# A change to a kernel

A Trainium2 kernel in raw Bass. Each change is traced through the code before it is run; then its result is given, and at the end why.

## The inputs

From the reference program:

~~~python
kernel_name = 'mk_dlrm_tower_d1_rec_r8_a5f555'
~~~

The reference program's inputs, by name, type and shape:

~~~text
dense_ctx: float32 [2048, 16]
ids: int32 [2048, 32]
tbl_0: float32 [1000, 64]
tbl_1: float32 [125000, 64]
tbl_2: float32 [1250, 64]
tbl_3: float32 [12500, 64]
tbl_4: float32 [12500, 64]
tbl_5: float32 [1250, 64]
tbl_6: float32 [1000, 64]
tbl_7: float32 [1000, 64]
tbl_8: float32 [12500, 64]
tbl_9: float32 [12500, 64]
tbl_10: float32 [125000, 64]
tbl_11: float32 [12500, 64]
tbl_12: float32 [125000, 64]
tbl_13: float32 [12500, 64]
tbl_14: float32 [1250, 64]
tbl_15: float32 [1000, 64]
tbl_16: float32 [1250, 64]
tbl_17: float32 [1250, 64]
tbl_18: float32 [12500, 64]
tbl_19: float32 [1000, 64]
tbl_20: float32 [12500, 64]
tbl_21: float32 [1000, 64]
tbl_22: float32 [1000, 64]
tbl_23: float32 [1000, 64]
tbl_24: float32 [1000, 64]
tbl_25: float32 [1000, 64]
tbl_26: float32 [1250, 64]
tbl_27: float32 [1250, 64]
tbl_28: float32 [1000, 64]
tbl_29: float32 [1000, 64]
tbl_30: float32 [1000, 64]
tbl_31: float32 [1000, 64]
W_top1: float32 [544, 512]
b_top1: float32 [512]
W_top2: float32 [512, 256]
b_top2: float32 [256]
W_top3: float32 [256, 1]
L0_rec_kernels: float32 [496, 64, 64]
~~~

## The kernel

This version passes the check below.

~~~python
import concourse.bass as bass
from concourse import mybir
from contextlib import ExitStack
P = 128
BATCH, FIELDS, DIM = 2048, 32, 64
DENSE = 16
N1, N2 = 512, 256
COUPLES = FIELDS // 2
TILE = 512
WIDTHS = [128, 384, 512, 512, 512]
TILES = len(WIDTHS)
GATHER_SLOTS = 8
XT_SLOTS = 20
FIRST_EXTRA = XT_SLOTS
EXTRAS = 4
Y_SLOTS = 3
GROUP_SLOTS = [4] * TILES
PROD_SLOTS = 8
SPLIT_WIDTH = 256
SETS = COUPLES // 4
QUADRANTS = 4
STRIPS = 32
J1, J2 = N1 // P, N2 // P
K_CHUNKS = [2, 4, 8, 8, 8, 8, 8, 8, 8, 8, 8, 8, 8, 8, 8, 8, 6]
def steps_of_tile():
    steps = []
    for k in range(COUPLES):
        if k == COUPLES - 1:
            steps += [("inner", SETS - 1, n) for n in range(3)]
        steps += [("pair", k, m) for m in range(k - k % 2)]
        if k % 4 == 0 and k:
            steps += [("inner", k // 4 - 1, n) for n in range(3)]
    return steps
def inner_units(s, n):
    a, b, c, d, e, f, g, h = range(8 * s, 8 * s + 8)
    return [((a, (c, d)), (h, (e, f))),
            ((c, (b, d)), (f, (e, g))),
            ((g, (e, h)), (b, (a, d)))][n]
def units_of(step):
    kind, k, m = step
    if kind == "pair":
        return (2 * k, (2 * m, 2 * m + 1)), (2 * k + 1, (2 * m, 2 * m + 1))
    return inner_units(k, m)
STEPS = steps_of_tile()
N_STEPS = len(STEPS)
UNITS = 2 * N_STEPS
CHUNK_STEPS = 2 * STRIPS
CHUNKS = -(-N_STEPS // CHUNK_STEPS)
PAIRS = FIELDS * (FIELDS - 1) // 2
assert sum(WIDTHS) == BATCH and 4 * UNITS // 2 >= PAIRS and sum(K_CHUNKS) == N_STEPS
def step_at(*step):
    return STEPS.index(step)
def k_chunk(d):
    c = 0
    while d >= sum(K_CHUNKS[:c + 1]):
        c += 1
    return c
def pack(t):
    return TILE // WIDTHS[t]
def step_columns(t):
    return 32 if WIDTHS[t] >= SPLIT_WIDTH else P
def groups(t):
    size = GROUP_SLOTS[t] * pack(t)
    return list(range(0, N_STEPS, size)) + [N_STEPS]
def group_number(t, d):
    return sum(len(groups(before)) - 1 for before in range(t)) + d // (GROUP_SLOTS[t] * pack(t))
def ends_chunk(t, g):
    end = groups(t)[g + 1]
    return end == N_STEPS or end % CHUNK_STEPS == 0
assert all(P % pack(t) == 0 and N_STEPS % pack(t) == 0 and CHUNK_STEPS % (GROUP_SLOTS[t] * pack(t)) == 0
           for t in range(TILES))
def unit_place(u):
    r = u % (QUADRANTS * STRIPS)
    return r % QUADRANTS, r // QUADRANTS
def last_step_of_couple(k):
    out = 0
    for d, (kind, a, b) in enumerate(STEPS):
        if kind == "pair" and k in (a, b) or kind == "inner" and a == k // 4:
            out = d
    return out
def first_step_of_couple(k):
    return min(d for d, (kind, a, _) in enumerate(STEPS) if kind == "pair" and a >= k)
def rowsets(t):
    return WIDTHS[t] // P
def first_block(t):
    return sum(WIDTHS[:t]) // P
def visits_ahead(t):
    return {1: [(0, 112), (2, 116)], 2: [(0, 100), (2, 112)]}.get(t, [(0, 84), (2, 100), (4, 116)])
def visits(t):
    early = {1: [(4, 4), (6, 14), (8, 26), (10, 44)], 2: [(4, 2), (6, 12), (8, 24), (10, 40)]}
    return early.get(t, [(6, 8), (8, 20), (10, 36)]) + [(12, 56), (14, 72)]
def mlp_steps(t):
    return (4, 4, 8, 12) if t == 1 else (4, 12, 20, 28)
def first_tile_work():
    work = {d: [] for d in range(N_STEPS)}
    p = pack(0)
    for k in range(COUPLES):
        d = first_step_of_couple(k)
        d = d if k <= 8 else d - 3 if k < COUPLES - 1 else step_at("inner", SETS - 1, 0) - 9
        work[d // p * p].append(("couple", 0, k))
    for s, d in enumerate((first_step_of_couple(4), step_at("inner", 1, 0) - 6, step_at("inner", 2, 0) - 8,
                           step_at("inner", SETS - 1, 0) - 7)):
        work[d // p * p].append(("extra", 0, s))
    for k, d in visits_ahead(1):
        work[d].append(("couples", 1, k))
    work[108].append(("fields", 0, 0))
    return work
def later_tile_work(t):
    work = {d: [] for d in range(N_STEPS)}
    p = pack(t)
    for d, what in zip(mlp_steps(t), (("mlp1", t - 1, 0), ("mlp1", t - 1, 1), ("mlp2", t - 1, 0), ("mlp3", t - 1, 0))):
        work[d].append(what)
    for k, d in visits(t):
        work[d // p * p].append(("couples", t, k))
    work[76].append(("fields", t, 0))
    if t + 1 < TILES:
        for k, d in visits_ahead(t + 1):
            work[d // p * p].append(("couples", t + 1, k))
    work[0].append(("extra", t, 0))
    for s in range(1, SETS):
        work[(step_at("inner", s - 1, 2) + 10) // p * p].append(("extra", t, s))
    return work
def plan(t):
    work = first_tile_work() if t == 0 else later_tile_work(t)
    order = []
    for d in range(N_STEPS):
        order += work[d]
        order.append(("step", t, d))
        if d + 1 in groups(t):
            g = groups(t).index(d + 1) - 1
            if g > 0:
                order.append(("sum", t, g - 1))
            elif t > 0:
                order.append(("sum", t - 1, len(groups(t - 1)) - 2))
    if t == TILES - 1:
        order.append(("sum", t, len(groups(t)) - 2))
        order += [("mlp1", t, 0), ("mlp1", t, 1), ("mlp2", t, 0), ("mlp3", t, 0)]
    return order
PLAN = [what for t in range(TILES) for what in plan(t)]
Y_ORDER = [what for what in PLAN if what[0] not in ("sum", "extra") and (what[0] != "step" or what[2] % pack(what[1]) == 0)]
Y_USES = {what: u for u, what in enumerate(Y_ORDER)}
def runs_of(t):
    runs, d = [], 0
    while d < N_STEPS:
        (kind, k, m), n = STEPS[d], 1
        if d % pack(t) < pack(t) - 1 and kind == "pair" and STEPS[d + 1] == ("pair", k, m + 1):
            n = 1 + (slot_of(t, m + 1) == slot_of(t, m) + 1)
        runs.append((d, n))
        d += n
    return runs
def y_use(kind, t, n):
    return Y_USES[(kind, t, n // pack(t) * pack(t) if kind == "step" else n)]
def copy_use(t, k):
    for what in [("couple", t, k)] + [("couples", t, k), ("couples", t, k - 1)]:
        if what in Y_USES:
            return Y_USES[what]
def act_uses_through(u):
    return sum(what[0] != "step" for what in Y_ORDER[:u + 1])
def copied(t, k):
    return act_uses_through(copy_use(t, k))
GATHER_LEAD = 56
STEPS_BEFORE = {}
_steps = 0
for _what in PLAN:
    STEPS_BEFORE[_what] = _steps
    _steps += _what[0] == "step"
FULL_STEPS = [0]
for _t in range(TILES):
    for _d in range(N_STEPS):
        FULL_STEPS.append(FULL_STEPS[-1] + WIDTHS[_t] / TILE)
def steps_before_gather(t, k, i):
    what = Y_ORDER[copy_use(t, k)]
    goal = FULL_STEPS[STEPS_BEFORE[what]] - GATHER_LEAD + i + 2 * rowsets(t) * (k - what[2])
    return sum(done <= goal for done in FULL_STEPS) - 1 if goal > 0 else 0
def slot_of(t, k):
    return (COUPLES * t + k) % XT_SLOTS
def slots_of(t, step):
    kind, k, m = step
    if kind == "pair":
        return slot_of(t, m), slot_of(t, m)
    return [(slot_of(t, 4 * k + 1), slot_of(t, 4 * k + 2)),
            (FIRST_EXTRA, FIRST_EXTRA + 2), (FIRST_EXTRA + 1, FIRST_EXTRA + 3)][m]
def tower_program(nc, dense, ids, tables, pair_k, w1, w1z, b1, w2, b2, w3, out):
    f32, i32 = mybir.dt.float32, mybir.dt.int32
    ACT = mybir.ActivationFunctionType
    ALU = mybir.AluOpType
    with ExitStack() as ctx:
        def sb(name, shape, dt=f32):
            return ctx.enter_context(nc.sbuf_tensor(name, shape, dt))
        def bank(name, shape):
            return ctx.enter_context(nc.psum_tensor(name, shape, f32))
        def sem(name):
            return ctx.enter_context(nc.semaphore(name))
        kw = sb("kw", [P, N_STEPS, P])
        xt = sb("xt", [P, XT_SLOTS + EXTRAS, TILE])
        prod = sb("prod", [P, PROD_SLOTS, 2 * TILE])
        rows = sb("rows", [P, GATHER_SLOTS, TILE // P, 2, DIM])
        h_in = sb("h_in", [P, CHUNKS, 2, TILE])
        z_rows = sb("z_rows", [P, TILE // P, 2, DIM])
        z_in = sb("z_in", [P, TILE])
        h1 = sb("h1", [P, J1, TILE])
        h2 = sb("h2", [P, J2, TILE])
        w1_sb = sb("w1_sb", [P, CHUNKS, 2, N1])
        w1z_sb = sb("w1z_sb", [P, N1])
        w2_sb = sb("w2_sb", [P, J1, N2])
        w3_sb = sb("w3_sb", [P, J2])
        b1_sb = sb("b1_sb", [P, J1])
        b2_sb = sb("b2_sb", [P, J2])
        ids_sb = sb("ids_sb", [P, BATCH // P, FIELDS], i32)
        ident = sb("ident", [P, P])
        ones_strip = sb("ones_strip", [P, 63])
        y_banks = [bank(f"y{i}", [P, 2, TILE]) for i in range(Y_SLOTS)]
        accs = bank("accs", [P, 2, TILE])
        first_ids_loaded = sem("first_ids_loaded")
        ids_loaded = sem("ids_loaded")
        ident_zeroed = sem("ident_zeroed")
        strip_zeroed = sem("strip_zeroed")
        consts_made = sem("consts_made")
        z_rows_zeroed = sem("z_rows_zeroed")
        k_loaded = [sem(f"k_loaded{c}") for c in range(len(K_CHUNKS))]
        gathered = [sem(f"gathered{s}") for s in range(GATHER_SLOTS)]
        extra_made = sem("extra_made")
        y_full = sem("y_full")
        y_read = sem("y_read")
        act_read = sem("act_read")
        half_read = sem("half_read")
        summed = sem("summed")
        acc_read = sem("acc_read")
        fields_summed = sem("fields_summed")
        fields_doubled = sem("fields_doubled")
        dense_loaded = sem("dense_loaded")
        small_loaded = sem("small_loaded")
        weights_loaded = sem("weights_loaded")
        out_stored = sem("out_stored")
        block = ctx.enter_context(nc.Block())
        def y_part(t, d, n=1):
            u, w, i = y_use("step", t, d), WIDTHS[t], d % pack(t)
            y = y_banks[u % Y_SLOTS][:, :, i * w:(i + n) * w]
            return y if n == 1 else y.rearrange("p h (s b) -> p s h b", s=n)
        def prod_part(t, d, n=1):
            w, i = WIDTHS[t], d % (GROUP_SLOTS[t] * pack(t))
            slot = PROD_SLOTS // 2 * (group_number(t, d) % 2) + i // pack(t)
            first = i % pack(t) * 2 * w
            part = prod[:, slot, first:first + 2 * n * w]
            return part.rearrange("p (h b) -> p h b", h=2) if n == 1 else part.rearrange("p (s h b) -> p s h b", s=n, h=2)
        def couple(t, k):
            return COUPLES * t + k
        def rows_in(n):
            return sum(16 * 2 * rowsets(m // COUPLES) for m in range(n % GATHER_SLOTS, n + 1, GATHER_SLOTS))
        @block.gpsimd
        def _(pool):
            pool.memset(ident[:], 0.0).then_inc(ident_zeroed, 1)
            pool.wait_ge(ident_zeroed, 1)
            pool.affine_select(out=ident[:], in_=ident[:], compare_op=ALU.not_equal, fill=1.0, base=0,
                               pattern=[[-1, P]], channel_multiplier=1).then_inc(consts_made, 1)
            pool.wait_ge(first_ids_loaded, 16)
            for t in range(TILES):
                if t == 1:
                    pool.wait_ge(ids_loaded, 16)
                for k in range(COUPLES):
                    n = couple(t, k)
                    s = n % GATHER_SLOTS
                    if n >= GATHER_SLOTS:
                        pool.wait_ge(y_full, copy_use(*divmod(n - GATHER_SLOTS, COUPLES)) + 1)
                        pool.wait_ge(fields_summed, n - GATHER_SLOTS + 1)
                    for h in range(2):
                        for c in range(rowsets(t)):
                            f = 2 * k + h
                            b = first_block(t) + c
                            steps = steps_before_gather(t, k, rowsets(t) * h + c) if t > 0 else 0
                            if steps > 0:
                                pool.wait_ge(y_read, steps)
                            pool.indirect_dma_start(
                                out=rows[:, s, c, h, :], out_offset=None, in_=tables[f],
                                in_offset=bass.IndirectOffsetOnAxis(ap=ids_sb[:, b, f:f + 1], axis=0)
                            ).then_inc(gathered[s], 16)
            for s in range(GATHER_SLOTS):
                pool.wait_ge(gathered[s], rows_in(COUPLES * TILES - GATHER_SLOTS + s))
        @block.sync
        def _(sp):
            sp.dma_start(ids_sb[:, 0:rowsets(0), :], ids[:, 0:rowsets(0), :]).then_inc(first_ids_loaded, 16)
            sp.dma_start(ids_sb[:, rowsets(0):, :], ids[:, rowsets(0):, :]).then_inc(ids_loaded, 16)
            first = 0
            for c, n in enumerate(K_CHUNKS):
                sp.dma_start(kw[:, first:first + n, :],
                             pair_k[:, first * P:(first + n) * P].rearrange("p (k e) -> p k e", e=P)
                             ).then_inc(k_loaded[c], 16)
                first += n
            sp.dma_start(b1_sb[:], b1).then_inc(small_loaded, 16)
            sp.dma_start(b2_sb[:], b2).then_inc(small_loaded, 16)
            sp.dma_start(w3_sb[:], w3).then_inc(small_loaded, 16)
            sp.dma_start(w1_sb[:], w1).then_inc(weights_loaded, 16)
            sp.dma_start(w1z_sb[:], w1z).then_inc(weights_loaded, 16)
            sp.dma_start(w2_sb[:], w2).then_inc(weights_loaded, 16)
            sp.wait_ge(z_rows_zeroed, 1)
            for t in range(TILES):
                if t > 0:
                    sp.wait_ge(y_full, y_use("fields", t - 1, 0) + 1)
                for half in range(2):
                    sp.dma_start(z_rows[:, 0:rowsets(t), half, FIELDS:FIELDS + DENSE],
                                 dense[:, first_block(t):first_block(t) + rowsets(t), :]).then_inc(dense_loaded, 16)
        @block.scalar
        def _(act):
            def copy_couples(t, k, count):
                u = copy_use(t, k)
                w = WIDTHS[t]
                act.wait_ge(y_full, u + 1)
                if couple(t, k) >= XT_SLOTS:
                    before, kb = divmod(couple(t, k) + count - 1 - XT_SLOTS, COUPLES)
                    act.wait_ge(y_read, N_STEPS * before + last_step_of_couple(kb) + 1)
                s = slot_of(t, k)
                nc.scalar.copy(xt[:, s:s + count, 0:w], y_banks[u % Y_SLOTS][:, 0:count, 0:w]).then_inc(act_read, 1)
            def make_extra(t, s):
                b, d, e = [slot_of(t, 4 * s + n) for n in range(3)]
                g = slot_of(t, 4 * s + 3)
                act.wait_ge(act_read, copied(t, 4 * s + 3))
                if s > 0:
                    act.wait_ge(y_read, N_STEPS * t + step_at("inner", s - 1, 2) + 1)
                elif t > 0:
                    act.wait_ge(y_read, N_STEPS * (t - 1) + step_at("inner", SETS - 1, 2) + 1)
                x0, x1, x2, x3 = range(FIRST_EXTRA, FIRST_EXTRA + EXTRAS)
                w = WIDTHS[t]
                nc.scalar.copy(xt[0:DIM, x0, 0:w], xt[DIM:P, b, 0:w]).then_inc(extra_made, 1)
                nc.scalar.copy(xt[0:DIM, x3, 0:w], xt[0:DIM, b, 0:w]).then_inc(extra_made, 1)
                nc.scalar.copy(xt[DIM:P, x0:x3 + 1:3, 0:w], xt[DIM:P, d:d + 1, 0:w].to_broadcast([DIM, 2, w])
                               ).then_inc(extra_made, 1)
                nc.scalar.copy(xt[0:DIM, x1:x2 + 1, 0:w], xt[0:DIM, e:e + 1, 0:w].to_broadcast([DIM, 2, w])
                               ).then_inc(extra_made, 1)
                nc.scalar.copy(xt[DIM:P, x2, 0:w], xt[0:DIM, g, 0:w]).then_inc(extra_made, 1)
                nc.scalar.copy(xt[DIM:P, x1, 0:w], xt[DIM:P, g, 0:w]).then_inc(extra_made, 1)
            def read_acc(t, c):
                act.wait_ge(summed, group_number(t, min(CHUNK_STEPS * (c + 1), N_STEPS) - 1) + 1)
                if t > 0:
                    act.wait_ge(y_full, y_use("mlp1", t - 1, 1) + 1)
                w = WIDTHS[t]
                nc.scalar.copy(h_in[:, c, :, 0:w], accs[:, :, 0:w]).then_inc(acc_read, 1)
            def read_fields(t):
                u = y_use("fields", t, 0)
                w = WIDTHS[t]
                act.wait_ge(y_full, u + 1)
                nc.scalar.copy(z_in[:, 0:w], y_banks[u % Y_SLOTS][:, 0, 0:w]).then_inc(act_read, 1)
            def read_mlp1(t, pair):
                u = y_use("mlp1", t, pair)
                w = WIDTHS[t]
                if t == 0 and pair == 0:
                    act.wait_ge(small_loaded, 48)
                elif pair == 0:
                    act.wait_ge(y_full, y_use("mlp2", t - 1, 0) + 1)
                    act.wait_ge(out_stored, 16 * t)
                act.wait_ge(y_full, u + 1)
                for h, done in enumerate((half_read, act_read)):
                    j = 2 * pair + h
                    nc.scalar.activation(h1[:, j, 0:w], y_banks[u % Y_SLOTS][:, h, 0:w], ACT.Relu,
                                         bias=b1_sb[:, j:j + 1]).then_inc(done, 1)
            def read_mlp2(t):
                u = y_use("mlp2", t, 0)
                w = WIDTHS[t]
                if t > 0:
                    act.wait_ge(y_full, y_use("mlp3", t - 1, 0) + 1)
                act.wait_ge(y_full, u + 1)
                for j, done in enumerate((half_read, act_read)):
                    nc.scalar.activation(h2[:, j, 0:w], y_banks[u % Y_SLOTS][:, j, 0:w], ACT.Relu,
                                         bias=b2_sb[:, j:j + 1]).then_inc(done, 1)
            def read_mlp3(t):
                u = y_use("mlp3", t, 0)
                w = WIDTHS[t]
                act.wait_ge(y_full, u + 1)
                nc.scalar.copy(h1[0:1, 0, 0:w], y_banks[u % Y_SLOTS][0:1, 0, 0:w]).then_inc(act_read, 1)
                act.wait_ge(act_read, act_uses_through(u))
                act.dma_start(out[0:1, P * first_block(t):P * first_block(t) + w], h1[0:1, 0, 0:w]
                              ).then_inc(out_stored, 16)
            for what, t, n in PLAN:
                if what == "couple":
                    copy_couples(t, n, 1)
                elif what == "couples":
                    copy_couples(t, n, 2)
                elif what == "extra":
                    make_extra(t, n)
                elif what == "sum" and ends_chunk(t, n):
                    read_acc(t, groups(t)[n] // CHUNK_STEPS)
                elif what == "fields":
                    read_fields(t)
                elif what == "mlp1":
                    read_mlp1(t, n)
                elif what == "mlp2":
                    read_mlp2(t)
                elif what == "mlp3":
                    read_mlp3(t)
            act.wait_ge(out_stored, 16 * TILES)
        @block.vector
        def _(dve):
            dve.memset(ones_strip[:], 0.0).then_inc(strip_zeroed, 1)
            dve.memset(z_rows[:], 0.0).then_inc(z_rows_zeroed, 1)
            dve.wait_ge(strip_zeroed, 1)
            dve.memset(ones_strip[:, STRIPS - 1:STRIPS], 1.0).then_inc(consts_made, 1)
            dve.wait_ge(z_rows_zeroed, 1)
            def field_sums(t, k):
                n = couple(t, k)
                dve.wait_ge(gathered[n % GATHER_SLOTS], rows_in(n))
                if k == 0 and t > 0:
                    dve.wait_ge(y_full, y_use("fields", t - 1, 0) + 1)
                nc.vector.reduce_sum(z_rows[:, 0:rowsets(t), 0, 2 * k:2 * k + 2],
                                     rows[:, n % GATHER_SLOTS, 0:rowsets(t), :, :], axis=mybir.AxisListType.X
                                     ).then_inc(fields_summed, 1)
                if k == COUPLES - 1:
                    dve.wait_ge(fields_summed, n + 1)
                    nc.vector.tensor_copy(z_rows[:, 0:rowsets(t), 1, 0:FIELDS], z_rows[:, 0:rowsets(t), 0, 0:FIELDS]
                                          ).then_inc(fields_doubled, 1)
            def multiply(t, d, n):
                g = group_number(t, d)
                w = WIDTHS[t]
                if d % pack(t) == 0:
                    dve.wait_ge(y_full, y_use("step", t, d) + 1)
                if g >= 2 and d in groups(t):
                    dve.wait_ge(summed, g - 1)
                if STEPS[d][0] == "inner" and STEPS[d][2] > 0:
                    dve.wait_ge(extra_made, 6 * (SETS * t + STEPS[d][1] + 1))
                m0, m1 = slots_of(t, STEPS[d])
                if n == 2:
                    x = xt[:, m0:m0 + 2, 0:w].rearrange("p s (h b) -> p s h b", h=1).to_broadcast([P, 2, 2, w])
                elif m0 == m1:
                    x = xt[:, m0:m0 + 1, 0:w].to_broadcast([P, 2, w])
                elif m0 < m1:
                    x = xt[:, m0:m1 + 1:m1 - m0, 0:w]
                nc.vector.tensor_tensor(prod_part(t, d, n), y_part(t, d, n), x, ALU.mult).then_inc(y_read, n)
            runs = [dict(runs_of(t)) for t in range(TILES)]
            for what, t, n in PLAN:
                if what == "couple":
                    field_sums(t, n)
                elif what == "couples":
                    for k in range(n, n + 2):
                        field_sums(t, k)
                elif what == "step" and n in runs[t]:
                    multiply(t, n, runs[t][n])
        @block.tensor
        def _(pe):
            def take_y(u):
                if u >= Y_SLOTS:
                    kind, t, d = Y_ORDER[u - Y_SLOTS]
                    if kind == "step":
                        pe.wait_ge(y_read, N_STEPS * t + d + pack(t))
                    else:
                        pe.wait_ge(act_read, act_uses_through(u - Y_SLOTS))
                return y_banks[u % Y_SLOTS]
            def transpose_couples(t, k, count):
                y = None
                for h in range(count):
                    n = couple(t, k + h)
                    s = n % GATHER_SLOTS
                    pe.wait_ge(gathered[s], rows_in(n))
                    if h == 0:
                        y = take_y(copy_use(t, k))
                    for c in range(rowsets(t)):
                        last = nc.tensor.transpose(y[:, h, P * c:P * c + P],
                                                   rows[:, s, c, :, :].rearrange("p h d -> p (h d)"), ident[:])
                last.then_inc(y_full, 1)
            def do_step(t, d):
                units = units_of(STEPS[d])
                pe.wait_ge(act_read, copied(t, max(units[0][0], units[1][0]) // 2))
                if t == 0 and (d == 0 or k_chunk(d) != k_chunk(d - 1)):
                    pe.wait_ge(k_loaded[k_chunk(d)], 16)
                if d % pack(t) == 0:
                    take_y(y_use("step", t, d))
                y = y_part(t, d)
                w = WIDTHS[t]
                size = step_columns(t)
                for first in range(0, P, size):
                    columns = slice(first, first + size)
                    for h in range(2):
                        part = slice(DIM * h, DIM * h + DIM)
                        last = nc.tensor.matmul(y[columns, h, :], kw[part, d, columns],
                                                xt[part, slot_of(t, units[h][0] // 2), 0:w], start=True, stop=True)
                if d % pack(t) == pack(t) - 1:
                    last.then_inc(y_full, 1)
            def sum_group(t, g):
                first, end = groups(t)[g:g + 2]
                c = CHUNKS * t + first // CHUNK_STEPS
                w = WIDTHS[t]
                if first % CHUNK_STEPS == 0 and c >= 1:
                    pe.wait_ge(acc_read, c)
                pe.wait_ge(y_read, N_STEPS * t + end)
                for u in range(2 * first, 2 * end):
                    q, s = unit_place(u)
                    for n in range(2):
                        part = slice(DIM * n, DIM * n + DIM)
                        last = nc.tensor.matmul(accs[32 * q:32 * q + 32, n, 0:w],
                                                ones_strip[part, STRIPS - 1 - s:2 * STRIPS - 1 - s],
                                                prod_part(t, u // 2)[part, u % 2, :], start=s == 0,
                                                stop=ends_chunk(t, g) and u >= 2 * end - QUADRANTS)
                last.then_inc(summed, 1)
            def transpose_fields(t):
                pe.wait_ge(fields_doubled, t + 1)
                pe.wait_ge(dense_loaded, 32 * (t + 1))
                y = take_y(y_use("fields", t, 0))
                for c in range(rowsets(t)):
                    last = nc.tensor.transpose(y[:, 0, P * c:P * c + P],
                                               z_rows[:, c, :, :].rearrange("p h d -> p (h d)"), ident[:])
                last.then_inc(y_full, 1)
            def mlp1(t, pair):
                if pair == 0:
                    if t == 0:
                        pe.wait_ge(weights_loaded, 48)
                    pe.wait_ge(act_read, act_uses_through(y_use("fields", t, 0)))
                    pe.wait_ge(acc_read, CHUNKS * (t + 1) - 1)
                w = WIDTHS[t]
                y = take_y(y_use("mlp1", t, pair))
                for h in range(2):
                    j = 2 * pair + h
                    for c in range(CHUNKS - 1):
                        for n in range(2):
                            nc.tensor.matmul(y[:, h, 0:w], w1_sb[:, c, n, j * P:(j + 1) * P], h_in[:, c, n, 0:w],
                                             start=c == 0 and n == 0, stop=False)
                for h in range(2):
                    part = slice(DIM * h, DIM * h + DIM)
                    j = 2 * pair + h
                    nc.tensor.matmul(y[:, h, 0:w], w1z_sb[part, j * P:(j + 1) * P], z_in[part, 0:w],
                                     start=False, stop=False)
                pe.wait_ge(acc_read, CHUNKS * (t + 1))
                for h in range(2):
                    j = 2 * pair + h
                    for n in range(2):
                        last = nc.tensor.matmul(y[:, h, 0:w], w1_sb[:, CHUNKS - 1, n, j * P:(j + 1) * P],
                                                h_in[:, CHUNKS - 1, n, 0:w], start=False, stop=n == 1)
                last.then_inc(y_full, 1)
            def mlp2(t):
                u = y_use("mlp2", t, 0)
                w = WIDTHS[t]
                for c in range(J1):
                    if c % 2 == 0:
                        pe.wait_ge(half_read, 3 * t + c // 2 + 1)
                    else:
                        pe.wait_ge(act_read, act_uses_through(y_use("mlp1", t, c // 2)))
                    if c == 0:
                        y = take_y(u)
                    for j in range(J2):
                        last = nc.tensor.matmul(y[:, j, 0:w], w2_sb[:, c, j * P:(j + 1) * P], h1[:, c, 0:w],
                                                start=c == 0, stop=c == J1 - 1)
                last.then_inc(y_full, 1)
            def mlp3(t):
                pe.wait_ge(half_read, 3 * t + 3)
                y = take_y(y_use("mlp3", t, 0))
                w = WIDTHS[t]
                for c in range(J2):
                    if c == J2 - 1:
                        pe.wait_ge(act_read, act_uses_through(y_use("mlp2", t, 0)))
                    last = nc.tensor.matmul(y[0:1, 0, 0:w], w3_sb[:, c:c + 1], h2[:, c, 0:w],
                                            start=c == 0, stop=c == J2 - 1)
                last.then_inc(y_full, 1)
            pe.wait_ge(consts_made, 2)
            for what, t, n in PLAN:
                if what == "couple":
                    transpose_couples(t, n, 1)
                elif what == "couples":
                    transpose_couples(t, n, 2)
                elif what == "step":
                    do_step(t, n)
                elif what == "sum":
                    sum_group(t, n)
                elif what == "fields":
                    transpose_fields(t)
                elif what == "mlp1":
                    mlp1(t, n)
                elif what == "mlp2":
                    mlp2(t)
                elif what == "mlp3":
                    mlp3(t)
def kernel(**inputs):
    import numpy as np
    import concourse.bacc as bacc
    from concourse.bass_utils import run_bass_kernel_spmd
    f32 = mybir.dt.float32
    nc = bacc.Bacc("TRN2", target_bir_lowering=False, num_devices=1)
    arrays = {}
    def dram_in(name, a):
        a = np.ascontiguousarray(a)
        arrays[name] = a
        return nc.dram_tensor(name, a.shape, mybir.dt.from_np(a.dtype), kind="ExternalInput").ap()
    ids = np.asarray(inputs["ids"]).reshape(BATCH // P, P, FIELDS).transpose(1, 0, 2)
    dense = np.asarray(inputs["dense_ctx"]).reshape(BATCH // P, P, DENSE).transpose(1, 0, 2)
    index = {}
    for i in range(FIELDS):
        for j in range(i + 1, FIELDS):
            index[(i, j)] = len(index)
    pair_k = np.asarray(inputs["L0_rec_kernels"])
    w_top1 = np.asarray(inputs["W_top1"])
    k = np.zeros((P, N_STEPS, P), pair_k.dtype)
    w1 = np.zeros((CHUNKS, 2, P, N1), w_top1.dtype)
    for d, step in enumerate(STEPS):
        for h, (i, targets) in enumerate(units_of(step)):
            u = 2 * d + h
            q, s = unit_place(u)
            for n, f in enumerate(targets):
                pair = index[(min(i, f), max(i, f))]
                k[DIM * h:DIM * h + DIM, d, DIM * n:DIM * n + DIM] = pair_k[pair] if i < f else pair_k[pair].T
                w1[u // (QUADRANTS * STRIPS), n, 32 * q + s] = w_top1[FIELDS + pair]
    w1z = np.zeros((P, N1), w_top1.dtype)
    for half in (0, DIM):
        w1z[half:half + FIELDS] = w_top1[:FIELDS]
        w1z[half + FIELDS:half + FIELDS + DENSE] = w_top1[FIELDS + PAIRS:]
    args = [
        dram_in("dense", dense),
        dram_in("ids", ids),
        [dram_in(f"tbl_{f}", np.asarray(inputs[f"tbl_{f}"])) for f in range(FIELDS)],
        dram_in("pair_k", k.reshape(P, N_STEPS * P)),
        dram_in("w1", w1.transpose(2, 0, 1, 3)),
        dram_in("w1z", w1z),
        dram_in("b1", np.asarray(inputs["b_top1"]).reshape(J1, P).T),
        dram_in("w2", np.asarray(inputs["W_top2"]).reshape(J1, P, N2).transpose(1, 0, 2)),
        dram_in("b2", np.asarray(inputs["b_top2"]).reshape(J2, P).T),
        dram_in("w3", np.asarray(inputs["W_top3"]).reshape(J2, P).T),
        nc.dram_tensor("out", (1, BATCH), f32, kind="ExternalOutput").ap(),
    ]
    tower_program(nc, *args)
    r = run_bass_kernel_spmd(nc, [arrays], core_ids=[0])
    return r.results[0]["out"].reshape(BATCH, 1)
~~~

## The check

Each version is built for the chip and then run in the instruction-level simulator with its race detector on. The run must end, and the outputs must be finite and agree with the reference within bounds. A version can fail by a data race, a semaphore race, a deadlock, NaN or inf, wrong values, a read of memory that it has not written, or a refusal by the build. The simulator fills memory that was never written with NaN and refuses most reads of bytes that still belong to an earlier tile.

## Change 1, to the kernel above

~~~diff
--- before.py
+++ after.py
@@ -9,8 +9,9 @@
 TILE = 512
 WIDTHS = [128, 384, 512, 512, 512]
 TILES = len(WIDTHS)
-GATHER_SLOTS = 8
-XT_SLOTS = 20
+GATHER_SLOTS = 7
+XT_SLOTS = 18
+HALF_SLOTS = 2
 FIRST_EXTRA = XT_SLOTS
 EXTRAS = 4
 Y_SLOTS = 3
@@ -84,11 +85,25 @@
     return WIDTHS[t] // P
 def first_block(t):
     return sum(WIDTHS[:t]) // P
-def visits_ahead(t):
-    return {1: [(0, 112), (2, 116)], 2: [(0, 100), (2, 112)]}.get(t, [(0, 84), (2, 100), (4, 116)])
-def visits(t):
-    early = {1: [(4, 4), (6, 14), (8, 26), (10, 44)], 2: [(4, 2), (6, 12), (8, 24), (10, 40)]}
-    return early.get(t, [(6, 8), (8, 20), (10, 36)]) + [(12, 56), (14, 72)]
+JOIN_MARGIN = 3
+JOIN_SPACING = 2.5
+JOIN_LEAD = 5
+def full_steps(t, d):
+    return (N_STEPS * sum(WIDTHS[:t]) + d * WIDTHS[t]) / TILE
+def join_at(t, k):
+    d = first_step_of_couple(k) if k < COUPLES - 1 else step_at("inner", SETS - 1, 0) - 6
+    at = full_steps(t, d) - JOIN_MARGIN
+    return at if k == COUPLES - 1 else min(at, join_at(t, k + 1) - JOIN_SPACING)
+def split_at(t, k):
+    return join_at(t, k) - JOIN_LEAD
+def moves_of(t):
+    moves = {d: [] for d in range(N_STEPS)}
+    events = [(at(u, k), what, u, k) for u in range(1, TILES) for k in range(COUPLES)
+              for what, at in (("split", split_at), ("join", join_at))]
+    for at, what, u, k in sorted(events):
+        if full_steps(t, 0) <= at < full_steps(t, N_STEPS):
+            moves[int((at - full_steps(t, 0)) * TILE / WIDTHS[t])].append((what, u, k))
+    return moves
 def mlp_steps(t):
     return (4, 4, 8, 12) if t == 1 else (4, 12, 20, 28)
 def first_tile_work():
@@ -101,30 +116,24 @@
     for s, d in enumerate((first_step_of_couple(4), step_at("inner", 1, 0) - 6, step_at("inner", 2, 0) - 8,
                            step_at("inner", SETS - 1, 0) - 7)):
         work[d // p * p].append(("extra", 0, s))
-    for k, d in visits_ahead(1):
-        work[d].append(("couples", 1, k))
     work[108].append(("fields", 0, 0))
     return work
 def later_tile_work(t):
     work = {d: [] for d in range(N_STEPS)}
-    p = pack(t)
     for d, what in zip(mlp_steps(t), (("mlp1", t - 1, 0), ("mlp1", t - 1, 1), ("mlp2", t - 1, 0), ("mlp3", t - 1, 0))):
         work[d].append(what)
-    for k, d in visits(t):
-        work[d // p * p].append(("couples", t, k))
-    work[76].append(("fields", t, 0))
-    if t + 1 < TILES:
-        for k, d in visits_ahead(t + 1):
-            work[d // p * p].append(("couples", t + 1, k))
+    work[108].append(("fields", t, 0))
     work[0].append(("extra", t, 0))
-    for s in range(1, SETS):
-        work[(step_at("inner", s - 1, 2) + 10) // p * p].append(("extra", t, s))
+    for n in range(1, SETS):
+        joined = int((join_at(t, 4 * n + 3) - full_steps(t, 0)) * TILE / WIDTHS[t])
+        work[max(step_at("inner", n - 1, 2) + 10, joined + 1)].append(("extra", t, n))
     return work
 def plan(t):
     work = first_tile_work() if t == 0 else later_tile_work(t)
+    moves = moves_of(t)
     order = []
     for d in range(N_STEPS):
-        order += work[d]
+        order += work[d] + moves[d]
         order.append(("step", t, d))
         if d + 1 in groups(t):
             g = groups(t).index(d + 1) - 1
@@ -137,7 +146,8 @@
         order += [("mlp1", t, 0), ("mlp1", t, 1), ("mlp2", t, 0), ("mlp3", t, 0)]
     return order
 PLAN = [what for t in range(TILES) for what in plan(t)]
-Y_ORDER = [what for what in PLAN if what[0] not in ("sum", "extra") and (what[0] != "step" or what[2] % pack(what[1]) == 0)]
+Y_ORDER = [what for what in PLAN if what[0] in ("couple", "fields", "mlp1", "mlp2", "mlp3")
+           or what[0] == "step" and what[2] % pack(what[1]) == 0]
 Y_USES = {what: u for u, what in enumerate(Y_ORDER)}
 def runs_of(t):
     runs, d = [], 0
@@ -150,27 +160,17 @@
     return runs
 def y_use(kind, t, n):
     return Y_USES[(kind, t, n // pack(t) * pack(t) if kind == "step" else n)]
-def copy_use(t, k):
-    for what in [("couple", t, k)] + [("couples", t, k), ("couples", t, k - 1)]:
-        if what in Y_USES:
-            return Y_USES[what]
+def move_number(t, k):
+    return COUPLES * (t - 1) + k
 def act_uses_through(u):
     return sum(what[0] != "step" for what in Y_ORDER[:u + 1])
-def copied(t, k):
-    return act_uses_through(copy_use(t, k))
-GATHER_LEAD = 56
-STEPS_BEFORE = {}
-_steps = 0
-for _what in PLAN:
-    STEPS_BEFORE[_what] = _steps
-    _steps += _what[0] == "step"
+GATHER_LEAD = 48
 FULL_STEPS = [0]
 for _t in range(TILES):
     for _d in range(N_STEPS):
         FULL_STEPS.append(FULL_STEPS[-1] + WIDTHS[_t] / TILE)
 def steps_before_gather(t, k, i):
-    what = Y_ORDER[copy_use(t, k)]
-    goal = FULL_STEPS[STEPS_BEFORE[what]] - GATHER_LEAD + i + 2 * rowsets(t) * (k - what[2])
+    goal = split_at(t, k) - GATHER_LEAD + i
     return sum(done <= goal for done in FULL_STEPS) - 1 if goal > 0 else 0
 def slot_of(t, k):
     return (COUPLES * t + k) % XT_SLOTS
@@ -181,7 +181,7 @@
     return [(slot_of(t, 4 * k + 1), slot_of(t, 4 * k + 2)),
             (FIRST_EXTRA, FIRST_EXTRA + 2), (FIRST_EXTRA + 1, FIRST_EXTRA + 3)][m]
 def tower_program(nc, dense, ids, tables, pair_k, w1, w1z, b1, w2, b2, w3, out):
-    f32, i32 = mybir.dt.float32, mybir.dt.int32
+    f32, i32, u16 = mybir.dt.float32, mybir.dt.int32, mybir.dt.uint16
     ACT = mybir.ActivationFunctionType
     ALU = mybir.AluOpType
     with ExitStack() as ctx:
@@ -196,10 +196,12 @@
         prod = sb("prod", [P, PROD_SLOTS, 2 * TILE])
         rows = sb("rows", [P, GATHER_SLOTS, TILE // P, 2, DIM])
         h_in = sb("h_in", [P, CHUNKS, 2, TILE])
-        z_rows = sb("z_rows", [P, TILE // P, 2, DIM])
+        split = sb("split", [P, HALF_SLOTS, 4 * TILE // P, P], u16)
+        halves = sb("halves", [P, HALF_SLOTS, 4 * TILE // P, P], u16)
+        z_rows = sb("z_rows", [P, 2, TILE // P, 2, DIM])
         z_in = sb("z_in", [P, TILE])
         h1 = sb("h1", [P, J1, TILE])
-        h2 = sb("h2", [P, J2, TILE])
+        h2 = h1[:, 0:J2, :]
         w1_sb = sb("w1_sb", [P, CHUNKS, 2, N1])
         w1z_sb = sb("w1z_sb", [P, N1])
         w2_sb = sb("w2_sb", [P, J1, N2])
@@ -228,7 +230,10 @@
         acc_read = sem("acc_read")
         fields_summed = sem("fields_summed")
         fields_doubled = sem("fields_doubled")
-        dense_loaded = sem("dense_loaded")
+        dense_loaded = [sem(f"dense_loaded{i}") for i in range(2)]
+        rows_split = sem("rows_split")
+        transposed = sem("transposed")
+        joined = sem("joined")
         small_loaded = sem("small_loaded")
         weights_loaded = sem("weights_loaded")
         out_stored = sem("out_stored")
@@ -261,7 +266,11 @@
                     n = couple(t, k)
                     s = n % GATHER_SLOTS
                     if n >= GATHER_SLOTS:
-                        pool.wait_ge(y_full, copy_use(*divmod(n - GATHER_SLOTS, COUPLES)) + 1)
+                        before, kb = divmod(n - GATHER_SLOTS, COUPLES)
+                        if before == 0:
+                            pool.wait_ge(y_full, y_use("couple", 0, kb) + 1)
+                        else:
+                            pool.wait_ge(rows_split, move_number(before, kb) + 1)
                         pool.wait_ge(fields_summed, n - GATHER_SLOTS + 1)
                     for h in range(2):
                         for c in range(rowsets(t)):
@@ -292,28 +301,55 @@
             sp.dma_start(w1_sb[:], w1).then_inc(weights_loaded, 16)
             sp.dma_start(w1z_sb[:], w1z).then_inc(weights_loaded, 16)
             sp.dma_start(w2_sb[:], w2).then_inc(weights_loaded, 16)
-            sp.wait_ge(z_rows_zeroed, 1)
-            for t in range(TILES):
-                if t > 0:
-                    sp.wait_ge(y_full, y_use("fields", t - 1, 0) + 1)
-                for half in range(2):
-                    sp.dma_start(z_rows[:, 0:rowsets(t), half, FIELDS:FIELDS + DENSE],
-                                 dense[:, first_block(t):first_block(t) + rowsets(t), :]).then_inc(dense_loaded, 16)
+            for t in range(1, TILES):
+                for k in range(COUPLES):
+                    i = move_number(t, k)
+                    slot, r = i % HALF_SLOTS, 2 * rowsets(t)
+                    sp.wait_ge(rows_split, i + 1)
+                    if i >= 1:
+                        sp.wait_ge(transposed, 16 * i)
+                    if i >= HALF_SLOTS:
+                        sp.wait_ge(joined, i - HALF_SLOTS + 1)
+                    sp.dma_start_transpose(halves[:, slot, 0:r, :],
+                                           split[:, slot, 0:r, :].rearrange("p c d -> p (c d)")
+                                           ).then_inc(transposed, 16)
+            sp.wait_ge(transposed, 16 * COUPLES * (TILES - 1))
         @block.scalar
         def _(act):
-            def copy_couples(t, k, count):
-                u = copy_use(t, k)
-                w = WIDTHS[t]
+            def load_dense(t):
+                for half in range(2):
+                    act.dma_start(z_rows[:, t % 2, 0:rowsets(t), half, FIELDS:FIELDS + DENSE],
+                                  dense[:, first_block(t):first_block(t) + rowsets(t), :]
+                                  ).then_inc(dense_loaded[t % 2], 16)
+            def copy_couple(k):
+                u = y_use("couple", 0, k)
+                w = WIDTHS[0]
                 act.wait_ge(y_full, u + 1)
-                if couple(t, k) >= XT_SLOTS:
-                    before, kb = divmod(couple(t, k) + count - 1 - XT_SLOTS, COUPLES)
+                nc.scalar.copy(xt[:, slot_of(0, k), 0:w], y_banks[u % Y_SLOTS][:, 0, 0:w]).then_inc(act_read, 1)
+            def split_rows(t, k):
+                n, i, r = couple(t, k), move_number(t, k), 2 * rowsets(t)
+                words = rows[:, n % GATHER_SLOTS, 0:rowsets(t), :, :].rearrange("p c h d -> p (c h d)").bitcast(u16)
+                act.wait_ge(gathered[n % GATHER_SLOTS], rows_in(n))
+                if i >= HALF_SLOTS:
+                    act.wait_ge(transposed, 16 * (i - HALF_SLOTS + 1))
+                nc.scalar.copy(split[:, i % HALF_SLOTS, 0:r, :].rearrange("p (s c) d -> p s (c d)", s=2),
+                               words.rearrange("p (n s) -> p s n", s=2)).then_inc(rows_split, 1)
+            def join_halves(t, k):
+                n, i, r, w = couple(t, k), move_number(t, k), 2 * rowsets(t), WIDTHS[t]
+                act.wait_ge(transposed, 16 * (i + 1))
+                if n >= XT_SLOTS:
+                    before, kb = divmod(n - XT_SLOTS, COUPLES)
                     act.wait_ge(y_read, N_STEPS * before + last_step_of_couple(kb) + 1)
-                s = slot_of(t, k)
-                nc.scalar.copy(xt[:, s:s + count, 0:w], y_banks[u % Y_SLOTS][:, 0:count, 0:w]).then_inc(act_read, 1)
+                nc.scalar.copy(xt[:, slot_of(t, k), 0:w].bitcast(u16).rearrange("p (n s) -> p s n", s=2),
+                               halves[:, i % HALF_SLOTS, 0:r, :].rearrange("p (s c) d -> p s (c d)", s=2)
+                               ).then_inc(joined, 1)
             def make_extra(t, s):
                 b, d, e = [slot_of(t, 4 * s + n) for n in range(3)]
                 g = slot_of(t, 4 * s + 3)
-                act.wait_ge(act_read, copied(t, 4 * s + 3))
+                if t == 0:
+                    act.wait_ge(act_read, act_uses_through(y_use("couple", 0, 4 * s + 3)))
+                else:
+                    act.wait_ge(joined, move_number(t, 4 * s + 3) + 1)
                 if s > 0:
                     act.wait_ge(y_read, N_STEPS * t + step_at("inner", s - 1, 2) + 1)
                 elif t > 0:
@@ -338,6 +374,8 @@
                 u = y_use("fields", t, 0)
                 w = WIDTHS[t]
                 act.wait_ge(y_full, u + 1)
+                if t + 2 < TILES:
+                    load_dense(t + 2)
                 nc.scalar.copy(z_in[:, 0:w], y_banks[u % Y_SLOTS][:, 0, 0:w]).then_inc(act_read, 1)
             def read_mlp1(t, pair):
                 u = y_use("mlp1", t, pair)
@@ -369,11 +407,16 @@
                 act.wait_ge(act_read, act_uses_through(u))
                 act.dma_start(out[0:1, P * first_block(t):P * first_block(t) + w], h1[0:1, 0, 0:w]
                               ).then_inc(out_stored, 16)
+            act.wait_ge(z_rows_zeroed, 1)
+            for t in range(2):
+                load_dense(t)
             for what, t, n in PLAN:
                 if what == "couple":
-                    copy_couples(t, n, 1)
-                elif what == "couples":
-                    copy_couples(t, n, 2)
+                    copy_couple(n)
+                elif what == "split":
+                    split_rows(t, n)
+                elif what == "join":
+                    join_halves(t, n)
                 elif what == "extra":
                     make_extra(t, n)
                 elif what == "sum" and ends_chunk(t, n):
@@ -397,15 +440,15 @@
             def field_sums(t, k):
                 n = couple(t, k)
                 dve.wait_ge(gathered[n % GATHER_SLOTS], rows_in(n))
-                if k == 0 and t > 0:
-                    dve.wait_ge(y_full, y_use("fields", t - 1, 0) + 1)
-                nc.vector.reduce_sum(z_rows[:, 0:rowsets(t), 0, 2 * k:2 * k + 2],
+                if k == 0 and t > 1:
+                    dve.wait_ge(y_full, y_use("fields", t - 2, 0) + 1)
+                nc.vector.reduce_sum(z_rows[:, t % 2, 0:rowsets(t), 0, 2 * k:2 * k + 2],
                                      rows[:, n % GATHER_SLOTS, 0:rowsets(t), :, :], axis=mybir.AxisListType.X
                                      ).then_inc(fields_summed, 1)
                 if k == COUPLES - 1:
                     dve.wait_ge(fields_summed, n + 1)
-                    nc.vector.tensor_copy(z_rows[:, 0:rowsets(t), 1, 0:FIELDS], z_rows[:, 0:rowsets(t), 0, 0:FIELDS]
-                                          ).then_inc(fields_doubled, 1)
+                    nc.vector.tensor_copy(z_rows[:, t % 2, 0:rowsets(t), 1, 0:FIELDS],
+                                          z_rows[:, t % 2, 0:rowsets(t), 0, 0:FIELDS]).then_inc(fields_doubled, 1)
             def multiply(t, d, n):
                 g = group_number(t, d)
                 w = WIDTHS[t]
@@ -422,14 +465,13 @@
                     x = xt[:, m0:m0 + 1, 0:w].to_broadcast([P, 2, w])
                 elif m0 < m1:
                     x = xt[:, m0:m1 + 1:m1 - m0, 0:w]
+                else:
+                    x = xt[:, m1:m0 + 1:m0 - m1, 0:w][:, ::-1, :]
                 nc.vector.tensor_tensor(prod_part(t, d, n), y_part(t, d, n), x, ALU.mult).then_inc(y_read, n)
             runs = [dict(runs_of(t)) for t in range(TILES)]
             for what, t, n in PLAN:
-                if what == "couple":
+                if what in ("couple", "split"):
                     field_sums(t, n)
-                elif what == "couples":
-                    for k in range(n, n + 2):
-                        field_sums(t, k)
                 elif what == "step" and n in runs[t]:
                     multiply(t, n, runs[t][n])
         @block.tensor
@@ -442,21 +484,21 @@
                     else:
                         pe.wait_ge(act_read, act_uses_through(u - Y_SLOTS))
                 return y_banks[u % Y_SLOTS]
-            def transpose_couples(t, k, count):
-                y = None
-                for h in range(count):
-                    n = couple(t, k + h)
-                    s = n % GATHER_SLOTS
-                    pe.wait_ge(gathered[s], rows_in(n))
-                    if h == 0:
-                        y = take_y(copy_use(t, k))
-                    for c in range(rowsets(t)):
-                        last = nc.tensor.transpose(y[:, h, P * c:P * c + P],
-                                                   rows[:, s, c, :, :].rearrange("p h d -> p (h d)"), ident[:])
+            def transpose_couple(k):
+                slot = k % GATHER_SLOTS
+                pe.wait_ge(gathered[slot], rows_in(k))
+                y = take_y(y_use("couple", 0, k))
+                for c in range(rowsets(0)):
+                    last = nc.tensor.transpose(y[:, 0, P * c:P * c + P],
+                                               rows[:, slot, c, :, :].rearrange("p h d -> p (h d)"), ident[:])
                 last.then_inc(y_full, 1)
             def do_step(t, d):
                 units = units_of(STEPS[d])
-                pe.wait_ge(act_read, copied(t, max(units[0][0], units[1][0]) // 2))
+                k = max(units[0][0], units[1][0]) // 2
+                if t == 0:
+                    pe.wait_ge(act_read, act_uses_through(y_use("couple", 0, k)))
+                else:
+                    pe.wait_ge(joined, move_number(t, k) + 1)
                 if t == 0 and (d == 0 or k_chunk(d) != k_chunk(d - 1)):
                     pe.wait_ge(k_loaded[k_chunk(d)], 16)
                 if d % pack(t) == 0:
@@ -490,11 +532,11 @@
                 last.then_inc(summed, 1)
             def transpose_fields(t):
                 pe.wait_ge(fields_doubled, t + 1)
-                pe.wait_ge(dense_loaded, 32 * (t + 1))
+                pe.wait_ge(dense_loaded[t % 2], 32 * (t // 2 + 1))
                 y = take_y(y_use("fields", t, 0))
                 for c in range(rowsets(t)):
                     last = nc.tensor.transpose(y[:, 0, P * c:P * c + P],
-                                               z_rows[:, c, :, :].rearrange("p h d -> p (h d)"), ident[:])
+                                               z_rows[:, t % 2, c, :, :].rearrange("p h d -> p (h d)"), ident[:])
                 last.then_inc(y_full, 1)
             def mlp1(t, pair):
                 if pair == 0:
@@ -549,9 +591,7 @@
             pe.wait_ge(consts_made, 2)
             for what, t, n in PLAN:
                 if what == "couple":
-                    transpose_couples(t, n, 1)
-                elif what == "couples":
-                    transpose_couples(t, n, 2)
+                    transpose_couple(n)
                 elif what == "step":
                     do_step(t, n)
                 elif what == "sum":
~~~

### Trace

1. The hunks in order.
- Constants: GATHER_SLOTS 8→7, XT_SLOTS 20→18, new HALF_SLOTS 2.
- `visits` tables replaced by `join_at`, `split_at`, `moves_of`; extras, fields and plan order moved.
- Y_ORDER loses later-tile couples; `copy_use` gives way to `move_number`; gather lead 48.
- Buffers: new `split`, `halves` (u16); `z_rows` doubled; `h2` aliases `h1`.
- Semaphores: `dense_loaded` becomes a list; `rows_split`, `transposed`, `joined` are new.
- Pool: slot reuse waits on `rows_split` for later tiles.
- SP: dense loads removed, DMA transposes added.
- ACT: `load_dense`, `split_rows`, `join_halves`, extras wait on `joined`.
- DVE: `z_rows[:, t % 2]`, reversed `x` branch, field sums at "split".
- PE: only tile 0 transposes couples; later steps wait on `joined`.

2. Space, bytes per partition. kw 124·128·4 = 63488; xt 22·2048 = 45056; prod 32768; rows 7·2048 = 14336; h_in 8192; split and halves 16384; z_rows 4096; z_in 2048; h1 8192; w1_sb 8192; w1z 2048; w2 4096; w3, b1, b2 32; ids 2048; ident 512; strip 252. The total is 211740. The Trainium skill's SBUF page gives about 208 KiB usable, 212992. It fits by about 1 KiB, with small padding inside that.

3. Data layout of the new path. `words` is [p, n, s], with s the 16-bit half; `split` holds block s·rowsets+c of 128 words. A transpose gives halves[hd, s·rowsets+c, p]. The join writes xt word (c·128+p), half s. That rebuilds the float at [hd, batch]. u16 integers pass exactly through ScalarE's fp32. The Trainium skill's DMA page asks for 2-byte data, HWDGE, SBUF destination, partitions a multiple of 16: all met, and only SP transposes, one at a time by `sp.wait_ge(transposed, 16 * i)`.

4. Slot reuse of `split` and `halves`. Split i waits `transposed` ≥ 16(i−1), so transpose i−2 has read the slot. Transpose i waits `joined` ≥ i−1, so join i−2 has read `halves`. Is join i−2 earlier on ACT than split i? Join spacing is at least 2.5 and lead is 5, so split i is never earlier; at a tie `sorted` puts "join" before "split". Closed.

5. Steps by number: couple 2 starts at 0, inner 0 at 8, inner 3 at 107–109, couple 15 at 110–123. For tile 1 (scale 0.75, base 31), join 15 is at 72.75, join 4 at 0, joins 3, 2, 1, 0 at −2.5, −5, −7.5, −10. So join (1,2) falls at 26, which is tile 0 step 104. Its wait: n = 18, `divmod(0, 16)` gives couple 0, whose last step is 110. ACT stops at plan step 104 until step 110 is multiplied. Is that a cycle?

6. Steps 104–110 need: extra (0,3), planned at 100 and so before; couple 15's copy, planned at 96; fields at 108, which PE can transpose without ACT. The bank take after fields that waits for ACT is three uses later, at step 116. DVE's field sums (1,4) need gather n = 20, which waits on tile 0 couple 13 only. So step 110 completes and ACT resumes. Joins (1,3) at 114 wait for step 111; (2,2) at tile 1 step 118 wait for 110. No cycle here.

7. Gather reuse inside the loop: n ≥ 7 waits on n−7's transpose (tile 0) or `rows_split`, and on `fields_summed`. ACT, PE and DVE reads are all covered.

8. The Pool's closing loop is unchanged text with a changed constant: `for s in range(GATHER_SLOTS): pool.wait_ge(gathered[s], rows_in(COUPLES * TILES - GATHER_SLOTS + s))`. With 8 slots, n = 72+s and 72 % 8 = 0, so n lands on slot s. With 7, n = 73+s and 73 % 7 = 3, so `rows_in` counts slot (s+3) % 7. Does each semaphore still reach the figure?

9. Each couple adds 32·rowsets to its slot: 32 in tile 0, 96 in tile 1, 128 after. Uses per slot (tile 0, tile 1, tiles 2–4):
- slots 0 and 1: 3, 2, 7 → 32·(3+6+28) = 1184.
- slot 2: 2, 3, 7 → 32·39 = 1248.
- slot 3: n = 3, 10; 17, 24, 31; 38, 45, 52, 59, 66, 73 → 32·(2+9+24) = 1120.
- slots 4, 5, 6: 2, 2, 7 → 32·36 = 1152.
Use counts are 12·3 + 11·4 = 80, as required.

10. The waits: s = 0 asks slot 3's 1120, has 1184. s = 1 asks 1152, has 1184. s = 2 asks 1152, has 1248. s = 3 asks `rows_in(76)`, slot 6's total 1152, while `gathered[3]` ends at 1120 and no further gather exists. The wait can never be met. s = 4 would also fail: 1184 against 1152.

11. `h2 = h1[:, 0:J2, :]`: ACT writes it in `read_mlp2` after `y_full` of mlp2, when PE has read all of h1. `read_mlp3` writes h1 row 0 after mlp3's `y_full`. The next `read_mlp1` waits `out_stored`. It closes.

12. `z_rows` parity: dense for t+2 is issued after fields t's `y_full`; field sums wait on fields t−2; `dense_loaded[t % 2]` ≥ 32·(t//2+1) counts two 16s per tile. The memset precedes both through `z_rows_zeroed`. It closes.

13. xt: the wrap 17→0 at tile 1, inner 0 uses the new reversed branch, giving slot 17 then slot 0, in the right order. `runs_of` breaks a run at the wrap. DVE reads follow PE's `joined` wait through `y_full`; overwrites wait on `last_step_of_couple`. It closes.

14. Ranking: no race, space or layout fault appears in the traced places. A certain fault, on every schedule, is in the Pool's last loop: slot 3's semaphore stops 32 short. The compute can finish, but the Pool queue never ends, so the run is forecast to end as a deadlock.

Verdict before the run: it deadlocks (chance of passing: 3 in 100).

### Result

The version failed with a data race.

~~~text
RaceCondition: Single-core race (core 0)
WRITE(rows) without proper synchronization with prior op READ(rows) which is DVE instruction #64, but this WRITE is only synchronized with DVE instructions through #58. The current op is SDMA packets on SWDGE queue 0 (qPoolDynamic) engines 0,1,2,3,4,5,6,7,8,9,10,11,12,13,14,15 (#56 on engine 0).
Prior Instruction I-3266 : DVE TensorReduce wait:S[gathered6]>=64 out=[dt.float32@z_rows_set+26:[[1024, 128], [1, 2]]] in=[dt.float32@rows_set+3072:[[3584, 128], [64, 2], [1, 64]]] op=AluOpType.add axis=AxisListType.X  update:S[fields_summed]++1
Current Instruction I-257 :  PL DMACopy out=[dt.float32@rows_set+3072:[[3584, 128], [1, 64]]] in=[dt.float32@tbl_8_set:[[64, 12500], [1, 64]], dt.int32@ids_sb_set+40:[[512, 128], [1, 1]], R[Pool_last_index_255]] queue=qPoolDynamic mode=Copy oob_is_err=True cce_op=AluOpType.bypass single_packet=False ant_dge_precooked=False  update:S[gathered6]+=16
~~~

## Trying a fix

The message names a Pool gather for table 8 and row block 1: tile 1, couple 4, n = 20, slot 6. The unordered DVE read takes slot 6 and writes `z_rows` offset 26: tile 0, couple 13. The Pool waits `fields_summed` for `n - GATHER_SLOTS + 1`, which is 14. That assumes sums in order of n. The new `moves_of` puts split (1,0) at step 64 and (1,1) at step 74, ahead of couple 13 at step 76; `field_sums` runs at each, so the fourteenth increment is (1,0)'s, and couple 13's is the sixteenth. A repair can count sums in plan order. The DVE wait `n + 1` before `tensor_copy` has the same slip: 16 against 20. The slot error of step 10 in the Pool's closing loop is mended too.

~~~diff
--- before.py
+++ after.py
@@ -161,4 +161,7 @@
 def y_use(kind, t, n):
     return Y_USES[(kind, t, n // pack(t) * pack(t) if kind == "step" else n)]
+SUM_ORDER = [(t, k) for what, t, k in PLAN if what in ("couple", "split")]
+def sums_through(t, k):
+    return SUM_ORDER.index((t, k)) + 1
 def move_number(t, k):
     return COUPLES * (t - 1) + k
@@ -272,5 +275,5 @@
                         else:
                             pool.wait_ge(rows_split, move_number(before, kb) + 1)
-                        pool.wait_ge(fields_summed, n - GATHER_SLOTS + 1)
+                        pool.wait_ge(fields_summed, sums_through(before, kb))
                     for h in range(2):
                         for c in range(rowsets(t)):
@@ -284,6 +287,6 @@
                                 in_offset=bass.IndirectOffsetOnAxis(ap=ids_sb[:, b, f:f + 1], axis=0)
                             ).then_inc(gathered[s], 16)
-            for s in range(GATHER_SLOTS):
-                pool.wait_ge(gathered[s], rows_in(COUPLES * TILES - GATHER_SLOTS + s))
+            for n in range(COUPLES * TILES - GATHER_SLOTS, COUPLES * TILES):
+                pool.wait_ge(gathered[n % GATHER_SLOTS], rows_in(n))
         @block.sync
         def _(sp):
@@ -447,5 +450,5 @@
                                      ).then_inc(fields_summed, 1)
                 if k == COUPLES - 1:
-                    dve.wait_ge(fields_summed, n + 1)
+                    dve.wait_ge(fields_summed, sums_through(t, k))
                     nc.vector.tensor_copy(z_rows[:, t % 2, 0:rowsets(t), 1, 0:FIELDS],
                                           z_rows[:, t % 2, 0:rowsets(t), 0, 0:FIELDS]).then_inc(fields_doubled, 1)
~~~

Each wait now names the increment of its own sum. The later counts add no cycle: gathers 20, 21 and 22 wait for counts 16, 18 and 20, which need gathers only through 17, 18 and 19, all issued earlier by the Pool. From tile 1 on, sums come in order of n and the figures are unchanged. The closing waits pair each slot with its last use. No space is added. The main risk is a hidden fault in the transpose path or its u16 views. Chance of passing: 82 in 100.

The patched version passed the check.

The patched version passed; it was not run on a chip. The run confirms that the race is gone and that no deadlock or second fault follows. The patch cures the fault and keeps the early splits, giving up no part of the change. No run tested the DVE or closing-loop hunk alone. The forecast's "the figures are unchanged" is false for tile 1's couples 0 to 3: 17, 18, 19, 20 become 14, 15, 17, 19.

## Why change 1 failed

The rule comes from the code: a wait on `fields_summed` covers a particular sum only if its figure is at least that sum's place in the order in which DVE issues the sums. In the first kernel `visits_ahead(1)` began at step 112, after tile 0's couple 15 at step 96, so that order was the order of n.

A chip could be harmed: nothing else orders the DMA after that DVE read (not run).

The trace in hindsight. Step 7 is false: "`fields_summed`. ACT, PE and DVE reads are all covered." It took count n − 6 to mean that couple n − 7 was summed, without listing DVE's order. Step 6 repeats it: gather n = 20 "waits on tile 0 couple 13 only". Step 5 had already put join (1,0) at −10; subtracting `JOIN_LEAD` and comparing step 64 with couple 13's step 76 would have shown the race.

Step 12 missed the same cause in the wait before `tensor_copy`: 15 earlier couples and four splits already make 19, above the 16 asked. The doubling copy then need not wait for its own reduce, a same-engine read-after-write that the Trainium skill's VectorE page measures as stale. The patched version's count of 20 removes this too.

Steps 8 to 10 recount correctly. That hang comes later than the race, so no run showed it; the patched version's `for n in range(...)` loop removes it. Step 14's "no race, space or layout fault appears in the traced places" is false with step 7, because the gather reuse traced there holds the race.

To carry over. When a change moves work between tiles in a shared plan, list the order in which the incrementing engine now issues it, and check that the figure of each counted wait is still at least the place of the operation it was meant for. For a semaphore that only one engine's compute increments, as DVE's sums do `fields_summed`, a larger figure is no race, but it must still be reachable.
